# A change to a kernel

A Trainium2 kernel in raw Bass. Each change is traced through the code before it is run; then its result is given, and at the end why.

## The inputs

From the reference program:

~~~python
kernel_name = 'mk_perceiver_d1_seqx_r2_6412f3'
~~~

The reference program's inputs, by name, type and shape:

~~~text
x: float32 [1, 512, 1024]
ctx_512: float32 [1, 8192, 256]
L0_xattn_Wq: float32 [1024, 1024]
L0_xattn_Wkv_expand: float32 [2048, 256]
L0_xattn_Wout: float32 [1024, 1024]
L0_attn_w_gate: float32 [5632, 1024]
L0_attn_norm_gate: float32 [1024]
L0_attn_w_down: float32 [1024, 2816]
L0_attn_norm_down: float32 [2816]
L0_ffn_rms_weight: float32 [1024]
L0_ffn_router_w: float32 [1024, 8]
L0_ffn_w_gate: float32 [8, 1024, 512]
L0_ffn_w_up: float32 [8, 1024, 512]
L0_ffn_w_down: float32 [8, 512, 1024]
L0_ffn_sw_gate: float32 [1024, 512]
L0_ffn_sw_up: float32 [1024, 512]
L0_ffn_sw_down: float32 [512, 1024]
~~~

## The kernel

This version passes the check below. Parts that the changes do not touch are left out, as marked.

~~~python
from contextlib import ExitStack
import concourse.bass as bass
from concourse import mybir
P = 128
TOK, DM, LAT = 512, 1024, 256
NT = TOK // P
KD = DM // P
KL = LAT // P
NH, HD = 16, 64
NPAIR = NH // 2
FB, KB = 2816, 22
GC, GW = 11, 256
NE, FE, KE = 8, 512, 4
# ... lines 14 to 16 left out
NS = 3
R = 160
TAIL_R = R - P
MAXT = NS + NE + (2 * TOK - 1) // R
XT_TILES = MAXT + 2
HEAD = ((0, 0), (0, 1), (0, 2), (1, 0), (1, 1), (1, 2), (0, 3), (1, 3))
BLK0 = NS - 1
GATHER = (XT_TILES - BLK0) * R
DRAM_TILES = MAXT + NT + 2
NZERO = (XT_TILES - NS) * R // (P // 2)
TB = (0, 1)
# ... lines 28 to 34 stand in the diff
YB = ((6, 0), (1, 2), (4, 5), (3, 7))
ZB = (0, 1, 4, 3)
WQA = 6
WARM = 20
HGRP = ((0, 8), (8, 16), (16, 22))
WO_ORDER = (0, 1, 3, 2)
M_FIRST = (2, 3, 4, 5, 0, 1)
LAST = ((8, 0), (8, 1), (9, 0), (9, 1), (10, 0), (10, 1), (8, 2), (8, 3), (9, 2), (9, 3), (10, 2), (10, 3))
DORD = (0, 2, 1, 3, 4, 5, 6, 7, 8, 9, 10)
RORD = (0, 2, 1, 3, 4, 5, 6, 7, 8, 9, 10)
HTB = ((2, 3, 2), (2, 3, 2), (2, 3, 4), (5, 4, 2))
# ... lines 46 to 58 left out
def program(nc, x, ctxT, wv, wqk, wo, wbit, n_gate, n_down, n_rms, wrt, wmoe, out, rows_dram):
    es = ExitStack()
    with es:
# ... lines 62 to 148 left out
        last = Region(a.at)
        ZERO = last("ZERO", [P, DM // 2], f32)
# ... lines 151 to 165 left out
        TD2 = b("TD2", [P, KB - 16, DM], bf16)
        HQT = [b(f"HQT{s}", [P, KB, P], bf16) for s in range(2)]
# ... lines 168 to 180 left out
        WH, WL = [None] * 3, [None] * 3
        WH[1:] = [c(f"WH{m}", [P, RAW * 2], f32r) for m in (1, 2)]
        HTH = c("HTH", [P, KE, P], f32r)
        HTL = c("HTL", [P, KE, P], f32r)
        SI = c("SI", [P, FE], f32)
        XT = nc.alloc_sbuf_tensor_at("XT", [P, KD, TAIL_R], f32, offset=HTH.manual_sbuf_range[0] + 4 * KE * 2 * R)
        assert c.at == HB.manual_sbuf_range[0]
        WH[0] = c("WH0", [P, RAW * 2], f32r)
        WL[0] = c("WL0", [P, RAW * 2], f32r)
        EX = c("EX", [P, KD, 2, R], f32r)
# ... lines 191 to 196 left out
        WL[1:] = [c(f"WL{m}", [P, RAW * 2], f32r) for m in (1, 2)]
# ... lines 198 to 202 left out
        HE = Region(a.at)("HE", [P, FE], f32)
# ... lines 204 to 219 left out
        H3T = [r(f"H3T{t}", [P, KD, P], f32) for t in range(2)]
        H3T += [nc.alloc_sbuf_tensor_at(f"H3T{t}", [P, KD, P], f32, offset=T.manual_sbuf_range[0])
# ... lines 222 to 228 left out
        bank = [BK[i // 3][:, i % 3 * 512:i % 3 * 512 + 512] if i < 6 else BK[i - 4][:, :] for i in range(8)]
        S = {}
        def s(name):
            if name not in S:
                S[name] = sem(name)
            return S[name]
        for n in ("const", "v_eps", "sqrt", "ln",
                  "x_in0", "x_in1", "x_in2", "x_in3", "ctx_in", "ctx_in2", "norm_in",
                  "xn", "xn_a", "wq_pe", "xt_pe", "xt_hi", "xt_lo", "ct_hi", "ct_lo", "wv_hi", "wv_lo", "v_pe", "v_ev", "wv_in",
                  "wq_hi", "wq_a", "q_pe", "k_pe", "q_hi", "q_lo", "k_hi", "k_lo", "vp_hi", "vp_lo", "s_pe",
                  "nmax", "exp", "rsum", "pn", "t_pe", "pt_hi", "pt_lo", "av_pe", "ot_hi", "ot_lo",
# ... lines 240 to 246 stand in the diff
            s(n)
        in_a = [sem(f"raw_a{j}") for j in range(5)]
        free_a = [sem(f"free_a{j}") for j in range(5)]
        in_x = [sem(f"raw_x{j}") for j in range(2)]
        sum_x = [sem(f"sum_x{j}") for j in range(2)]
        in_b = [sem(f"raw_b{j}") for j in range(4)]
        in_c = [sem(f"raw_c{j}") for j in range(6)]
        free_c = [sem(f"free_c{j}") for j in range(6)]
        blk = es.enter_context(nc.Block())
        def r3(ap, n):
            return ap.rearrange("p (a b) -> p a b", a=n)
        def three(e, dst, pairs, first, last):
            m, n = None, len(pairs)
            for i, (sh, sl, mh, ml) in enumerate(pairs):
                for j, (st, mv) in enumerate(((sh, mh), (sh, ml), (sl, mh))):
                    m = e.matmul(dst, st, mv, start=first and i == 0 and j == 0, stop=last and i == n - 1 and j == 2)
            return m
        def highs(e, dst, pairs, first=True):
            for i, (sh, mh, ml) in enumerate(pairs):
                e.matmul(dst, sh, mh, start=first and i == 0, stop=False)
# ... lines 267 to 290 left out
        def group_of(e, gi):
            e_n = CNT[0:1, bass.ds(gi, 1)] if not isinstance(gi, int) else CNT[0:1, gi:gi + 1]
            e_t = CNT[0:1, bass.ds(gi + 10, 1)] if not isinstance(gi, int) else CNT[0:1, gi + 10:gi + 11]
            return e.value_load(e_n, min_val=1, max_val=NT), e.value_load(e_t, min_val=NS, max_val=MAXT - 1)
        def waits(e, *pairs):
            at = [(s(n) if isinstance(n, str) else n, v if isinstance(v, int) else e.snap(v)) for n, v in pairs]
            for sm, v in at:
                e.wait_ge(sm, v)
# ... lines 299 to 334 left out
        def _(e):
# ... lines 336 to 425 left out
            def group_loads(gi, first):
                for j in (1, 2, 3, 0, 4, 5) if first else range(6):
                    if first and j < 4:
                        e.wait_ge(s("ternd"), DORD.index((10, 5, 6, 7)[j]) + 1)
                    elif first:
                        e.wait_ge(s("d_pe"), 2 * NT)
                    else:
                        e.wait_ge(free_c[j], gi)
                    e.dma_start(RC[j][:, :], wmoe[bass.ds(gi * 6 + j, 1), :, :].rearrange("a p n -> p (a n)"))\
# ... lines 435 to 438 left out
            e.wait_ge(s("cnt"), 1)
            e.wait_ge(s("zero"), 16 * NZERO)
            e.wait_ge(s("h3"), NT)
            total = e.value_load(CNT[0:1, 31:32], min_val=NS + NE, max_val=MAXT)
            row = e.snap((total - BLK0) * R)
            e.dma_start(rows_dram[bass.ds(row, P), :], H3[:, NS, :]).then_inc(s("x_in3"), 16)
# ... lines 445 to 452 left out
            e.wait_ge(s("et_lo"), 3 * NS + 1)
            e.dma_start(XY[XTAIL, :], rows_dram[2 * R + P:3 * R, :]).then_inc(s("e_in"), 16)
            def store(t):
                row, tail = e.snap((t - NS) * R), e.snap((t - NS) * R + P)
                waits(e, ("ys_a", t + 1), ("ys_d", t + 1), ("y_st", t * 32 + 32))
                e.dma_start(rows_dram[bass.ds(row, P), :], YS[:, :]).then_inc(s("y_st"), 16)
                e.dma_start(rows_dram[bass.ds(tail, TAIL_R), :], XY[YTAIL, :]).then_inc(s("y_st"), 16)
            def tile(t):
                row, tail = e.snap((t - NS + 3) * R), e.snap((t - NS + 3) * R + P)
                store(t)
                e.wait_ge(s("et_pe"), t * 2 + 4)
                e.dma_start(XG[:, :], rows_dram[bass.ds(row, P), :]).then_inc(s("e_in"), 16)
                e.dma_start(XY[XTAIL, :], rows_dram[bass.ds(tail, TAIL_R), :]).then_inc(s("e_in"), 16)
            with e.Fori(1, NE) as gi:
                group_loads(gi + 1, False)
                n, t0 = group_of(e, gi)
                with e.Fori(0, n) as i:
                    tile(t0 + i)
            for j in range(6):
                e.wait_ge(free_c[j], NE + 1)
# ... lines 473 to 477 left out
            waits(e, ("y_st", total * 32 + 64), ("e_in", total * 32 + 64))
# ... lines 479 to 488 left out
        def _(e):
# ... lines 490 to 505 left out
            def zero_rows(half):
                src = rows_dram[bass.ds(half * (P // 2) + R * (NS - BLK0), P // 2), :]
                e.dma_start(src.rearrange("a (u v) -> (a u) v", u=2), ZERO[:, :]).then_inc(s("zero"), 16)
# ... lines 509 to 542 left out
            def wo_lo(m):
                e.wait_ge(s("wo_hi"), WO_ORDER.index(m) + 1)
                e.tensor_tensor(WOL[m][:, :, :], r3(RA[WO_SLOTS[m]][:, :], 2), WOH[m][:, :, :].bitcast(f32),
# ... lines 546 to 560 left out
            own["pool"] = Own(e, "pself")
            def newton(n):
# ... lines 563 to 566 left out
                for step in range(3):
# ... lines 568 to 571 left out
                    if step < 2:
# ... lines 573 to 586 left out
            e.wait_ge(s("slots"), 1)
            e.wait_ge(s("h3"), NT)
            e.wait_ge(s("zero"), 16 * NZERO)
            for k in range(2):
                for t in range(NT):
                    e.indirect_dma_start(rows_dram[0:GATHER, :], bass.IndirectOffsetOnAxis(ap=SLOT[:, k, t:t + 1], axis=0),
                                         H3[:, t, :], None).then_inc(s("scat"), 16)
            e.wait_ge(s("scat"), 16 * 2 * NT)
            e.sem_inc(s("rows"), 1)
            with e.Fori(2, NE + 1) as gi:
                waits(e, ("m_hi", gi * 6 + 6))
                at = slice(RAW, 2 * RAW)
                e.tensor_tensor(WL[2][:, at], RC[5][:, :], WH[2][:, at].bitcast(f32), ALU.subtract).then_inc(free_c[5], 1)
            for j in range(4):
                e.wait_ge(free_c[j], NE + 2)
# ... lines 602 to 608 left out
        def _(e):
# ... lines 610 to 627 left out
            def rows_t_lo(t):
                for q in range(2):
                    n = 2 * t + q
                    e.wait_ge(s("xt_hi"), n + 1)
                    e.tensor_tensor(XTL[:, 4 * q:4 * q + 4, t * P:t * P + P], r3(bank[2 + n % 4], 4),
# ... lines 633 to 694 left out
            def wo_lo(m):
                e.wait_ge(s("wo_hi"), WO_ORDER.index(m) + 1)
                e.tensor_tensor(WOL[m][:, :, :], r3(RA[WO_SLOTS[m]][:, :], 2), WOH[m][:, :, :].bitcast(f32),
# ... lines 698 to 783 left out
            def block_stats(u, t, n, at, width):
                waits(e, ("h", n + 9))
                e.bn_stats(BH[:, t, bass.ds(u, 1), :].rearrange("p a b -> p (a b)"), HB[:, t, bass.ds(at, width)])\
                    .then_inc(s("hst"), 1)
            def unit_max(u, at, width, t0=0, t1=NT):
                waits(e, ("hnd", u * 4 + t1))
# ... lines 790 to 868 left out
            def hidden_integers(t, k0=0, k1=KB):
# ... lines 870 to 874 left out
            def second_residual(t):
# ... lines 876 to 880 left out
                ins.then_inc(s("x3"), 1)
            def split(gi, m, qs=(0, 1)):
                for q in qs:
                    j = 2 * m + q
                    e.wait_ge(s("m_hi"), gi * 6 + (M_FIRST[j] if isinstance(gi, int) and gi == 1 else j) + 1)
                    e.tensor_tensor(WL[m][:, q * RAW:q * RAW + RAW], RC[j][:, :],
                                    WH[m][:, q * RAW:q * RAW + RAW].bitcast(f32), ALU.subtract)\
                        .then_inc(free_c[j], 1)
            def rows_lo(t):
                for q in range(2):
                    e.wait_ge(s("et_hi"), t * 3 + q + 1)
                    e.tensor_tensor(EX[:, 4 * q:4 * q + 4, 1, 0:P], r3(bank[4 + q], 4),
                                    EX[:, 4 * q:4 * q + 4, 0, 0:P].bitcast(f32), ALU.subtract).then_inc(s("et_lo"), 1 + q)
            def tail_rows(t, to=XT):
                waits(e, ("e_in", t * 32 + 32))
                for j in range(4):
                    at = slice(TAIL_R * j, TAIL_R * j + TAIL_R)
                    ins = e.transpose(to[at, :, :], r3(XY[XTAIL, :], KD)[:, :, at])
                ins.then_inc(s("et_lo"), 1)
            def first_rows_lo():
                e.wait_ge(s("et_hi"), NS * 3 + 1)
                e.tensor_tensor(EX[:, :, 1, P:R], XT0[:, :, :], EX[:, :, 0, P:R].bitcast(f32), ALU.subtract)
                for q in range(2):
                    ks = slice(4 * q, 4 * q + 4)
                    e.wait_ge(s("x_in1"), 17 + q)
                    e.tensor_tensor(EX[:, ks, 1, 0:P], r3(bank[TB_FIRST[q]], 4), XH0[:, ks, :].bitcast(f32),
                                    ALU.subtract).then_inc(s("et_lo"), 1)
            def routed_lo(t, at=TB):
                for q in range(2):
                    ks = slice(4 * q, 4 * q + 4)
                    e.wait_ge(s("et_hi"), t * 3 + q + 1)
                    ins = e.tensor_tensor(EX[:, ks, 1, 0:P], r3(bank[at[q]], 4), EX[:, ks, 0, 0:P].bitcast(f32), ALU.subtract)
                    if q == 0:
                        ins.then_inc(s("et_lo"), 1)
                e.wait_ge(s("et_hi"), t * 3 + 3)
                e.tensor_tensor(EX[:, :, 1, P:R], XT[:, :, :], EX[:, :, 0, P:R].bitcast(f32), ALU.subtract)\
                    .then_inc(s("et_lo"), 1)
            def gate_sum(t, q):
                waits(e, ("gate_a", t * 3 + q + 1))
                v = SR[:, 2 * q:2 * q + 2, :]
                e.tensor_tensor(v, routed_columns(2 * q, 2, 0), v, ALU.add).then_inc(s("hsum"), 1)
            def routed_product(t):
                waits(e, ("gate_a", t * 3 + 3))
                for n, (f, m) in enumerate(((0, 2), (2, 1), (3, 1))):
                    waits(e, ("up_pe", t * 4 + f + m))
# ... lines 926 to 928 left out
                    waits(e, ("hsum", t * 5 + n + 3))
# ... lines 930 to 934 left out
            def routed_hidden_lo(t, q):
                ks = slice(2 * q, 2 * q + 2)
                e.wait_ge(s("ht_hi"), t * 2 + q + 1)
                e.tensor_tensor(HX[:, ks, R:R + TAIL_R], SR[:, ks, P:R], HX[:, ks, P:R].bitcast(f32), ALU.subtract)
                e.tensor_tensor(HX[:, ks, R + TAIL_R:2 * R], SR[:, ks, 0:P], HX[:, ks, 0:P].bitcast(f32), ALU.subtract)\
                    .then_inc(s("ht_lo"), 1)
            def hidden_product(t):
                waits(e, ("gate_a", t * 3 + 3), ("up_pe", t * 4 + 4))
# ... lines 943 to 945 left out
                if isinstance(t, int) and t == 0:
                    e.wait_ge(s("pos_pe"), 1)
                    e.tensor_copy(POS[:, :], bank[7][:, 64:104]).then_inc(s("pos_rd"), 1)
            def hidden_lo(t, hi=HTH, lo=HTL):
                for q in range(2):
                    e.wait_ge(s("ht_hi"), t * 2 + q + 1)
                    e.tensor_tensor(lo[:, 2 * q:2 * q + 2, :], r3(bank[6 + q][:, 0:256], 2),
# ... lines 953 to 956 left out
            def shared_tile(t):
                hidden(t)
                rows_lo(t + 1)
            def shared_result(t, n, at=2):
                waits(e, ("y2_pe", n + 2))
                for q in range(2):
                    v = XRES[:, t, q * 512:q * 512 + 512]
                    ins = e.tensor_tensor(v, bank[at + q], v, ALU.add)
                ins.then_inc(s("ys_d"), 1)
            def result(t):
                waits(e, ("y2_pe", t + 1), ("y_st", t * 32 + 32))
                e.tensor_copy(YS[:, 512:1024], bank[AB[1]])
                waits(e, ("ys_a", t + 1))
                for q in range(2):
# ... lines 971 to 979 stand in the diff
                e.sem_inc(s("v_eps"), 1)
                veps[0] += 1
                o(e.scalar_tensor_tensor(out=H3[:, t, :], in0=XRES[:, t, :], scalar=col(1)[:, one], in1=NR[:, :],
                                         op0=ALU.add, op1=ALU.mult))
                inv_sqrt(e, col(2)[:, one], col(3)[:, one], col(5)[:, one], veps[0])
                e.sem_inc(s("ln"), 1)
            for n in range(6):
                last_block(n)
                last_stats(n)
                if n == 2:
# ... lines 990 to 1003 left out
            for ks in HGRP:
                hidden_integers(1, *ks)
# ... lines 1006 to 1017 left out
            down_clamp(9)
            last_maximum(4, 2, 8 * GW, 3 * GW, 27)
            down_clamp(10)
            hidden_scale(2, 8, 5)
            for ks in HGRP:
                hidden_integers(2, *ks)
            down_scale(0)
            second_residual(0)
            down_scale(2)
            hidden_integers(3)
            e.wait_ge(s("x3"), 1)
            e.wait_ge(s("nr_in"), 16)
            router_rows(0)
            for t in range(1, NT):
# ... lines 1032 to 1047 stand in the diff
            e.wait_ge(s("lg_pe"), NT)
            e.wait_ge(s("zero"), 16 * NZERO)
            e.tensor_copy(HE[0:8, :], bank[7][0:8, :]).then_inc(s("lgs"), 1)
            split(0, 2, (1,))
            e.wait_ge(s("lgt_pe"), 1)
            o(e.tensor_copy(LG[:, :, :], bank[7][:, 0:32].rearrange("p (a b) -> p a b", a=NT)))
            for t in range(NT):
                ins = e.max(M8[:, t, :], LG[:, t, :])
            o(ins)
            for t in range(NT):
                ins = e.max_index(I8[:, t, :], M8[:, t, :], LG[:, t, :])
            o(ins)
            o(e.tensor_copy(I8F[:, :, :], I8[:, :, :]))
            e.tensor_tensor(E1[:, :, :], M8[:, :, 1:2], M8[:, :, 0:1], ALU.subtract).then_inc(s("top"), 1)
# ... lines 1062 to 1067 left out
            e.wait_ge(s("pos_rd"), 1)
# ... lines 1069 to 1080 left out
            e.tensor_copy(CNT[:, :], CTF[0:1, :]).then_inc(s("cnt"), 1)
# ... lines 1082 to 1089 left out
            e.tensor_scalar(SLOT[:, :, :].rearrange("p a b -> p (a b)"), SLF[:, :], float(-BLK0 * R), None, ALU.add)\
                .then_inc(s("slots"), 1)
            e.sem_inc(s("ys_d"), NS - 1)
            e.wait_ge(s("e1"), 1)
# ... lines 1094 to 1097 left out
            rows_lo(2)
            shared_result(0, NS - 1)
            split(1, 2)
            tail_rows(NS, XT0)
            split(1, 0, (0,))
            first_rows_lo()
            hidden_product(NS - 1)
            split(1, 0, (1,))
# ... lines 1106 to 1108 left out
            split(1, 1)
# ... lines 1110 to 1118 left out
            def split_most(gi):
                for m in range(3):
                    split(gi, m, (0, 1) if m < 2 else (0,))
            e.wait_ge(s("cnt"), 1)
            with e.Fori(1, NE) as gi:
                n, t0 = group_of(e, gi)
                with e.Fori(0, n) as i:
                    tile(t0 + i)
                split_most(gi + 1)
# ... lines 1128 to 1131 left out
            split(NE + 1, 0)
            result(total)
            split(NE + 1, 1)
            split(NE + 1, 2)
# ... lines 1136 to 1147 left out
            waits(e, ("ys_d", total + 2))
            routed(1)
            routed(2, "ys_d")
            waits(e, ("ys_d", total + 3), ("y2_pe", total + 3))
# ... lines 1152 to 1157 left out
            waits(e, ("y2_pe", total + 4))
# ... lines 1159 to 1164 left out
        def _(e):
            e.preload_act_table(ACT.Sqrt)
            def context_hi(m):
                e.wait_ge(s(("ctx_in", "ctx_in2")[m]), 16)
                e.activation(CTH[:, m, :], CTX[:, m, :], ACT.Copy).then_inc(s("ct_hi"), 1)
            def value_weights(m, q):
                e.wait_ge((s("wv_in"), in_a[0])[m], 16)
                cs = slice(q * 512, q * 512 + 512)
                e.activation(WVH[:, m, cs], RA[0][:, m * DM + q * 512:m * DM + q * 512 + 512], ACT.Copy)\
# ... lines 1174 to 1180 left out
            def v_evac(n):
                q, t = 1 - n // NT, n % NT
                e.wait_ge(s("v_pe"), n + 1)
                e.activation(V[:, t, q * 512:q * 512 + 512], bank[VB[q][t]], ACT.Copy).then_inc(s("v_ev"), 1)
# ... lines 1185 to 1188 left out
            def xt_evac(t):
                for q in range(2):
                    n = 2 * t + q
                    e.wait_ge(s("xt_pe"), n + 1)
                    e.activation(XTH[:, 4 * q:4 * q + 4, t * P:t * P + P], r3(bank[2 + n % 4], 4), ACT.Copy)\
# ... lines 1194 to 1197 left out
            for q, at in enumerate((slice(0, WQA * P), slice(WQA * P, STRIP))):
                if q == 0:
                    e.wait_ge(in_x[1], 16)
                e.activation(WQH[:, :, :].rearrange("p a b -> p (a b)")[:, at], RX[1][:, at], ACT.Copy)\
# ... lines 1202 to 1212 left out
            def absum_kept(j, chunk, n, last):
                if last:
                    e.wait_ge(*last)
# ... lines 1216 to 1218 left out
            def k_split(c):
                e.wait_ge(s("k_pe"), c + 1)
                e.activation(KH[:, :], bank[7], ACT.Copy).then_inc(s("k_hi"), 1)
            def q_split(c):
                e.wait_ge(s("q_pe"), c + 1)
                e.activation(QH[:, :], bank[6], ACT.Copy, scale=HD ** -0.5).then_inc(s("q_hi"), 1)
            def values_hi(c):
                e.activation(VH[:, :, 0:3:2, :], V[:, :, bass.ds(c * P, P)].rearrange("p t (a b) -> p t a b", a=2),
                             ACT.Copy).then_inc(s("vp_hi"), 1)
# ... lines 1228 to 1235 left out
            def probs_hi(c):
                for h in range(2):
                    e.wait_ge(s("t_pe"), c * 2 + h + 1)
                    e.activation(PTH[h][:, :], STR[h][:, 0:STRIP], ACT.Copy).then_inc(s("pt_hi"), 1)
            def out_hi(c):
                e.wait_ge(s("av_pe"), c + 1)
                e.activation(OTH[:, bass.ds(c, 1), :].rearrange("p a n -> p (a n)"), bank[7], ACT.Copy)\
# ... lines 1243 to 1254 left out
            def wo_hi(m):
                j = WO_SLOTS[m]
                e.wait_ge(in_a[j], 16 * WO_IN[m])
                e.activation(WOH[m][:, :, :], r3(RA[j][:, :], 2), ACT.Copy).then_inc(s("wo_hi"), 1)
# ... lines 1259 to 1290 left out
            def rows_out(t):
                e.wait_ge(s("zt_pe"), t + 1)
                e.activation(XQ[:, :, t * P:t * P + P], r3(bank[ZB[t]].bitcast(bf16), 8), ACT.Copy)\
                    .then_inc(s("xq"), 1)
            def rounded(j, use):
                if not isinstance(use, int) or use:
                    e.wait_ge(in_b[j], use * 16)
                e.activation(RB16[j], RB[j][:, :], ACT.Copy, scale=SW[:, 0:1]).then_inc(s("rnd"), 1)
            def rounded_down(i):
# ... lines 1300 to 1304 left out
                e.activation(raw[:, :].bitcast(i16)[:, 0:RAW], raw[:, :], ACT.Copy, scale=SW[:, 1:2])\
# ... lines 1306 to 1333 left out
            def head_block(n):
# ... lines 1335 to 1337 left out
                elif n == 0:
# ... lines 1339 to 1349 left out
            def gate_block(c, t):
                n = 4 * c + t
                waits(e, ("g_pe", n + 2), ("h", n + 5))
# ... lines 1353 to 1370 left out
            def last_block(n):
                c, t = LAST[n]
                waits(e, ("g_pe", 32 + n + 2), ("h", 8 + 32 + n - 4 + 1))
# ... lines 1374 to 1379 left out
            def hidden_t(t, qs=(0, 1, 2)):
                for q in qs:
                    k0, k1 = HGRP[q]
                    e.wait_ge(s("ht_pe"), 3 * t + q + 1)
                    e.activation(HQT[(t + 1) % 2][:, k0:k1, :], r3(bank[HTB[t][q]].bitcast(bf16)[:, 0:P * (k1 - k0)], k1 - k0),
                                 ACT.Copy).then_inc(s("hqt"), 1)
            def split(gi, t0, ms=(0, 1, 2), qs=(0, 1)):
                for m in ms:
                    if t0 is not None:
                        e.wait_ge(s(("gate_pe", "up_pe", "y2_pe")[m]), t0 + 1 if m == 2 else t0 * (2, 4)[m])
                    for q in qs:
                        e.wait_ge(in_c[2 * m + q], gi * 16 + 16)
                        e.activation(WH[m][:, q * RAW:q * RAW + RAW], RC[2 * m + q][:, :], ACT.Copy)\
                            .then_inc(s("m_hi"), 1)
            def router_root(t):
                root(e, col(2)[:, t:t + 1], col(3)[:, t:t + 1])
            def router_scale(t):
                e.wait_ge(s("ln"), t + 2)
                e.activation(H3[:, t, :], H3[:, t, :], ACT.Copy, scale=col(5)[:, t:t + 1]).then_inc(s("h3"), 1)
            def router_rows(t):
# ... lines 1400 to 1407 stand in the diff
            hidden_t(0, (2,))
            e.wait_ge(s("ternd"), DORD.index(3) + 1)
            hidden_t(1)
            rounded_down(8)
            rounded_down(9)
            rounded_down(10)
            hidden_t(2)
# ... lines 1415 to 1423 stand in the diff
                    e.activation(EX[:, 4 * q:4 * q + 4, 0, 0:P], r3(bank[4 + q], 4), ACT.Copy).then_inc(s("et_hi"), 1 + q)
            def first_rows_hi():
                e.wait_ge(s("et_lo"), NS * 3 + 1)
                e.activation(EX[:, :, 0, P:R], XT0[:, :, :], ACT.Copy).then_inc(s("et_hi"), 1)
                for q in range(2):
                    e.wait_ge(s("et_pe"), NS * 2 + q + 1)
                    e.activation(XH0[:, 4 * q:4 * q + 4, :], r3(bank[TB_FIRST[q]], 4), ACT.Copy).then_inc(s("x_in1"), 1)
                e.wait_ge(s("up_pe"), NS * 4)
                for q in range(2):
                    e.wait_ge(s("et_lo"), NS * 3 + 2 + q)
                    e.activation(EX[:, 4 * q:4 * q + 4, 0, 0:P], r3(bank[TB_FIRST[q]], 4), ACT.Copy).then_inc(s("et_hi"), 1)
            def routed_hi(t, at=TB):
                for q in range(2):
                    e.wait_ge(s("et_pe"), t * 2 + q + 1)
# ... lines 1438 to 1456 stand in the diff
                for q in range(2):
                    ins = e.activation(XY[YTAIL, q * 512:q * 512 + 512], bank[6 + q][XTAIL, :], ACT.Copy)
                ins.then_inc(s("ys_a"), 1)
            def hidden(t, n, hi=HTH):
                e.wait_ge(s("gate_pe"), t * 2 + 2)
                e.activation(SI[:, :], bank[0], ACT.Silu).then_inc(s("gate_a"), 3)
                if n == NS - 1:
                    split(1, NS, (0,))
                    first_rows_hi()
                for q in range(2):
                    e.wait_ge(s("ht2_pe"), n * 2 + q + 1)
                    e.activation(hi[:, 2 * q:2 * q + 2, :], r3(bank[6 + q][:, 0:256], 2), ACT.Copy)\
                        .then_inc(s("ht_hi"), 1)
                if n < NS - 1:
                    rows_hi(t + 1)
            def tile(t):
                result(t)
                for q in range(2):
                    waits(e, ("gate_pe", t * 2 + q + 1))
                    e.activation(SR[:, 2 * q:2 * q + 2, :], routed_columns(2 * q, 2, 1), ACT.Copy)\
                        .then_inc(s("gate_a"), 1)
                for q in range(2):
                    ks = slice(2 * q, 2 * q + 2)
                    waits(e, ("hsum", t * 5 + q + 1))
                    ins = e.activation(SR[:, ks, :], SR[:, ks, :], ACT.Silu)
                ins.then_inc(s("gate_a"), 1)
                for q in range(2):
                    ks = slice(2 * q, 2 * q + 2)
                    e.wait_ge(s("eh"), t * 2 + q + 1)
                    e.activation(HX[:, ks, 0:R], SR[:, ks, :], ACT.Copy).then_inc(s("ht_hi"), 1)
                routed_hi(t + 1)
            hidden(0, 0)
            e.wait_ge(s("top"), 1)
            e.activation(WT[:, 1, :], E1[:, :, :].rearrange("p a b -> p (a b)"), ACT.Exp).then_inc(s("e1"), 1)
            hidden(1, 1, HT1H)
            split(1, NS, (2,))
# ... lines 1493 to 1495 left out
            split(1, NS, (1,))
            e.wait_ge(s("ys_d"), NS)
            e.wait_ge(s("ht_lo"), 2 * NS)
            e.wait_ge(s("cnt"), 1)
            with e.Fori(1, NE) as gi:
                n, t0 = group_of(e, gi)
                with e.Fori(0, n) as i:
                    tile(t0 + i)
                split(gi + 1, t0 + n)
# ... lines 1505 to 1508 left out
            split(NE + 1, total, (0,))
            split(NE + 1, total, (1,), (0,))
            result(total)
            split(NE + 1, total, (1,), (1,))
            split(NE + 1, total, (2,))
            hidden(total, NS)
        @blk.tensor
        def _(e):
# ... lines 1517 to 1553 left out
            def part(ks, hi, lo, at):
                return [(WQH[:, at + k, :], WQL[:, at + k, :], hi[:, k, :], lo[:, k, :]) for k in ks]
# ... lines 1556 to 1569 left out
            def scores(c):
                for h in range(2):
                    for col, n, first in MBLK:
                        e.matmul(STR[h][:, col:col + n], IDB[:, :], MASK[:, 0:n], start=first, stop=False,
# ... lines 1574 to 1595 left out
            def attend(c, more):
# ... lines 1597 to 1599 left out
                for n, (V1, P1, h) in enumerate(((VH, PTH, 0), (VL, PTH, 0), (VH, PTH, 1), (VL, PTH, 1),
# ... lines 1601 to 1603 left out
                    elif n > 3:
# ... lines 1605 to 1622 left out
            def wout(t, q, ks, first, last):
                cs = slice(q * 512, q * 512 + 512)
                return three(e, bank[YB[t][q]],
                             [(OTH[:, k, t * P:t * P + P], OTL[:, k, t * P:t * P + P],
                               WOH[k // 2][:, k % 2, cs], WOL[k // 2][:, k % 2, cs]) for k in ks], first, last)
# ... lines 1628 to 1697 left out
            def down_part(t, q, k0, k1):
                for k in range(k0, k1):
                    m = e.matmul(bank[DB[t][q]], HQT[(t + 1) % 2][:, k, :],
                                 (TD1[:, k, :] if k < 16 else TD2[:, k - 16, :])[:, q * 512:q * 512 + 512],
                                 start=k == 0, stop=k == KB - 1)
                if k1 == KB:
                    m.then_inc(s("d_pe"), 1)
# ... lines 1705 to 1710 left out
            down_part(0, 0, 0, 6)
            hidden_t(0, (2,))
            down_ready(3)
            down_part(0, 0, 6, 8)
            down_part(0, 1, 0, 8)
            hidden_t(1)
            for q in range(2):
                e.wait_ge(s("h"), 8 + 32 + LAST.index((9, 2 + q)) + 1)
                down_part(1, q, 0, 8)
            for k0, i in ((8, 5), (12, 7)):
                down_ready(i)
                for q in range(2):
                    down_part(0, q, k0, k0 + 4)
            e.wait_ge(s("hqt"), 5)
            for q in range(2):
                down_part(1, q, 8, 16)
            down_ready(9)
            for q in range(2):
                down_part(0, q, 16, 20)
            down_ready(10)
            for q in range(2):
                down_part(0, q, 20, KB)
            down_part(1, 0, 16, KB)
            hidden_t(2, (0,))
            down_part(1, 1, 16, KB)
            e.wait_ge(s("h"), 8 + 44)
            hidden_t(2, (1, 2))
            e.wait_ge(s("x3"), 1)
            for g, ks in enumerate(HGRP):
                e.wait_ge(s("hqt"), 7 + g)
                down_part(2, 0, *ks)
# ... lines 1742 to 1765 stand in the diff
                m.then_inc(s("lg_pe"), 1)
            def logits_t():
                e.wait_ge(s("lgs"), 1)
                for t in range(NT):
                    m = e.transpose(bank[7][:, 8 * t:8 * t + 8], HE[0:8, t * P:t * P + P], IDF[0:8, 0:8])
                m.then_inc(s("lgt_pe"), 1)
            def ranks():
                e.wait_ge(s("slots_m"), 1)
                for t in range(NT):
                    for u in range(t + 1):
                        e.matmul(bank[7][:, 64 + 8 * t:72 + 8 * t], (TRI if u == t else ONEB)[:, :], MSB[:, u, :],
                                 start=u == 0, stop=u == t)
                for t in range(NT):
                    m = e.matmul(bank[7][:, 96:104], ONEB[:, :], MSB[:, t, :], start=t == 0, stop=t == NT - 1)
                m.then_inc(s("pos_pe"), 1)
            def rows_t(q, rows, at=(4, 5)):
                for k in range(4):
                    cs = slice((4 * q + k) * P, (4 * q + k + 1) * P)
                    m = e.transpose(bank[at[q]][:, k * P:k * P + P], rows[:, cs], IDF[:, :])
                m.then_inc(s("et_pe"), 1)
            def routed_rows(t, at=TB):
# ... lines 1787 to 1804 stand in the diff
                    if k == 4:
                        e.wait_ge(free_c[3], 1)
                    e.matmul(bank[1], EX[:, k, 1, 0:P], WH[1][:, k * FE:k * FE + FE], start=k == 0, stop=False)
                e.wait_ge(s("ys_d"), NS)
                routed_rows(NS, TB_FIRST)
                e.wait_ge(s("cnt"), 1)
                tiles_first.append(e.value_load(CNT[0:1, 1:2], min_val=1, max_val=NT))
                for k in range(KD):
                    e.matmul(bank[1], EX[:, k, 0, 0:P], WH[1][:, k * FE:k * FE + FE], start=False, stop=False)
                    m = e.matmul(bank[1], EX[:, k, 0, 0:P], WL[1][:, k * FE:k * FE + FE], start=False, stop=k == KD - 1)
# ... lines 1815 to 1824 stand in the diff
                    for q in range(2):
                        if m or q:
# ... lines 1827 to 1839 stand in the diff
                    waits(e, ("ys_a", t + 1), ("ys_d", t + 1), (free_c[4], gi + 1), (free_c[5], gi + 1))
                    kept_result(HT1H, HT1L, 2)
                if n == 0:
                    ranks()
                for h in range(2):
                    e.wait_ge(s("eh"), t * 2 + h + 1)
                    if h == 1 and n == 0:
                        e.wait_ge(s("pos_rd"), 1)
                    for k in (2 * h, 2 * h + 1):
                        m = e.transpose(bank[6 + h][:, k % 2 * P:k % 2 * P + P], HE[:, k * P:k * P + P], IDF[:, :])
# ... lines 1850 to 1852 left out
                elif n < NS - 1:
                    rows_t(1, H3[:, n + 1, :])
                    if n == 0:
                        waits(e, ("ht_hi", 2), (free_c[4], 1), (free_c[5], 1))
                    first_result(n)
            def tails(h, rows=None):
# ... lines 1859 to 1863 left out
                for q in range(2):
                    for k in (2 * h, 2 * h + 1):
                        n = 4 * q + 2 * (k % 2)
                        if k:
                            e.matmul(bank[6 + q][XTAIL, :], HX[:, k, P:R], WL[2][:, down_at(k, q)], start=False, stop=False)
                            row_block(n)
                        mm = e.matmul(bank[6 + q][0:2 * TAIL_R, :], HX[:, k, P:R + TAIL_R], WH[2][:, down_at(k, q)],
                                      start=k == 0, stop=k == KE - 1)
                        row_block(n if k == 0 else n + 1)
                        if k == 0:
                            e.matmul(bank[6 + q][XTAIL, :], HX[:, k, P:R], WL[2][:, down_at(k, q)], start=False, stop=False)
                            row_block(n + 1)
                return mm
            def gate_halves():
                for f in range(2):
                    for k in range(KD):
                        at = slice(k * FE + f * P, k * FE + f * P + P)
                        e.matmul(bank[GBK[f]][:, 0:2 * R], WH[0][:, at], EX[:, k, :, :].rearrange("p a b -> p (a b)"),
                                 start=k == 0, stop=False)
                for f in range(2):
                    for k in range(4):
                        at = slice(k * FE + f * P, k * FE + f * P + P)
                        e.matmul(bank[GBK[f]][:, 0:R], WL[0][:, at], EX[:, k, 0, :], start=False, stop=False)
            def gate_rest():
                for f in range(2):
                    for k in range(4, KD):
                        at = slice(k * FE + f * P, k * FE + f * P + P)
                        mm = e.matmul(bank[GBK[f]][:, 0:R], WL[0][:, at], EX[:, k, 0, :], start=False, stop=k == KD - 1)
                mm.then_inc(s("gate_pe"), 1)
            def routed_tile(t, gi):
                waits(e, ("et_lo", t * 3 + 3), (free_c[0], gi + 1), ("m_hi", gi * 6 + 2))
                gate_halves()
                waits(e, (free_c[1], gi + 1))
                gate_rest()
                for m in range(2):
                    if m:
                        waits(e, (free_c[2], gi + 1), (free_c[3], gi + 1))
                    for f in range(2 - 2 * m, KE):
                        if m and f % 2 == 0:
                            waits(e, ("hsum", t * 5 + f // 2 + 1))
                        for k in range(KD):
                            at = slice(k * FE + f * P, k * FE + f * P + P)
                            if k == KD - 1:
                                e.matmul(bank[GBK[f]][:, 0:R], WL[m][:, at], EX[:, k, 0, :], start=False, stop=False)
                            mm = e.matmul(bank[GBK[f]][:, 0:2 * R], WH[m][:, at],
                                          EX[:, k, :, :].rearrange("p a b -> p (a b)"), start=k == 0, stop=k == KD - 1)
                            if k < KD - 1:
                                e.matmul(bank[GBK[f]][:, 0:R], WL[m][:, at], EX[:, k, 0, :], start=False, stop=False)
                        if m:
                            mm.then_inc(s("up_pe"), 1)
                        elif f % 2:
                            mm.then_inc(s("gate_pe"), 1)
                waits(e, ("hsum", t * 5 + 3), ("ht_lo", t * 2 + 1), ("ys_a", t + 1), ("ys_d", t + 1), (free_c[4], gi + 1),
                      ("e_in", t * 32 + 64))
                tails(0, XG)
                for q in range(2):
                    highs(e, bank[AB[q]], [(HX[:, k, 0:P], WH[2][:, down_at(k, q)], WL[2][:, down_at(k, q)]) for k in (0, 1)])
                waits(e, ("ht_hi", t * 2 + 2), (free_c[5], gi + 1))
                for q in range(2):
                    highs(e, bank[AB[q]], [(HX[:, k, 0:P], WH[2][:, down_at(k, q)], WL[2][:, down_at(k, q)]) for k in (2, 3)],
                          False)
                e.wait_ge(s("ht_lo"), t * 2 + 2)
                for q in range(2):
                    lows(e, bank[AB[q]], [(HX[:, k, R + TAIL_R:2 * R], WH[2][:, down_at(k, q)]) for k in range(KE)])
# ... lines 1928 to 1939 left out
            def y_high(h, q, hi=HTH):
                return [(hi[:, k, :], WH[2][:, down_at(k, q)], WL[2][:, down_at(k, q)]) for k in (2 * h, 2 * h + 1)]
            def y_low(q, lo=HTL):
                return [(lo[:, k, :], WH[2][:, down_at(k, q)]) for k in range(KE)]
# ... lines 1944 to 1946 left out
                        highs(e, bank[to + q], y_high(h, q, hi), h == 0)
                    m = lows(e, bank[to + q], y_low(q, lo))
                m.then_inc(s("y2_pe"), 1)
            def last_result(t):
                kept_result(HTKH, HTKL, 4)
                waits(e, ("ys_d", t + 2), ("ht_hi", t * 2 + 2))
                for q in range(2):
                    for h in range(2):
                        highs(e, bank[2 + q], y_high(h, q), h == 0)
                    if q == 0:
# ... lines 1957 to 1964 stand in the diff
            e.wait_ge(s("et_hi"), NS * 3 + 3)
            e.wait_ge(s("m_hi"), 10)
            with e.Fori(0, tiles_first[0]) as i:
                routed_tile(i + NS, 1)
            with e.Fori(2, NE) as gi:
                n, t0 = group_of(e, gi)
                with e.Fori(0, n) as i:
                    routed_tile(t0 + i, gi)
            n, t0 = group_of(e, NE)
            with e.Fori(0, n) as i:
# ... lines 1975 to 2022 left out
~~~

## The check

Each version is built for the chip and then run in the instruction-level simulator with its race detector on. The run must end, and the outputs must be finite and agree with the reference within bounds. A version can fail by a data race, a semaphore race, a deadlock, NaN or inf, wrong values, a read of memory that it has not written, or a refusal by the build. The simulator fills memory that was never written with NaN and refuses most reads of bytes that still belong to an earlier tile.

## Change 1, to the kernel above

~~~diff
--- before.py
+++ after.py
@@ -28,7 +28,7 @@
 TB_FIRST = (2, 5)
 GBK = (0, 1, 3, 4)
 AB = (2, 5)
-HB3 = ((4, 5), (6, 1), (2, 3), (6, 1))
+HB3 = ((4, 5), (6, 1), (4, 5), (6, 1))
 VB = ((6, 7, 0, 1), (2, 3, 4, 5))
 WO_SLOTS = (4, 3, 0, 2)
 WO_IN = (6, 8, 9, 8)
@@ -240,7 +240,7 @@
                   "nd_in", "nr_in", "gscale", "raw_d", "raw_8", "rnd_d", "ternd", "hst", "hmx", "wo_hi", "wo_d", "wo_p", "x2",
                   "y_tile", "hnd", "wsum", "wsum_pe", "wscale", "zq", "zt_pe", "xq",
                   "rnd", "tern_a", "tern", "g_pe", "silu", "h", "hq", "ht_pe", "hqt", "d_pe", "x3", "sh_last",
-                  "h3", "h3t_pe", "h3t_a", "h3t_d", "lg_pe", "lgs", "lgt_pe", "pos_rd", "top", "e1", "pos_pe", "cnt", "slots", "scat", "pself", "zero",
+                  "h3", "h3t_pe", "h3t_a", "lg_pe", "lgs", "lgt_pe", "pos_rd", "top", "e1", "pos_pe", "cnt", "slots", "scat", "pself", "zero",
                   "dself",
                   "slots_m", "rows", "y_all", "m_hi", "e_in", "et_pe", "et_hi", "et_lo", "gate_pe", "up_pe", "gate_a", "hsum", "eh", "ht2_pe",
                   "ht_hi", "ht_lo", "y2_pe", "ys_a", "ys_d", "y_st", "fin_in0", "fin_in1", "fin_in2", "fin_in3", "fin_b0", "fin_b1", "fin_b2", "fin_b3", "fin", "out"):
@@ -971,9 +971,6 @@
                     v = XY[YTAIL, q * 512:q * 512 + 512]
                     ins = e.tensor_tensor(v, bank[6 + q][YTAIL, :], v, ALU.add)
                 ins.then_inc(s("ys_d"), 1)
-            def router_evac(t):
-                e.wait_ge(s("h3t_pe"), 2 * t)
-                e.tensor_copy(H3T[t][:, 4:8, :], r3(bank[HB3[t][1]], 4)).then_inc(s("h3t_d"), 1)
             def router_rows(t):
                 one = slice(t, t + 1)
                 tile_stats(e, t, 1e-6)
@@ -1032,16 +1029,14 @@
                 if t == NT - 1:
                     split(0, 0, (0,))
                 second_residual(t)
-                if t == NT - 1:
-                    split(0, 0, (1,))
+                if t == NT - 2:
+                    e.wait_ge(s("h3t_a"), 2)
+                    rows_lo(0)
                 e.wait_ge(s("x3"), t + 1)
                 router_rows(t)
-            rows_lo(0)
-            router_evac(1)
-            router_evac(2)
+            split(0, 0, (1,))
             e.wait_ge(s("lg_pe"), 1)
             split(0, 1, (0,))
-            router_evac(3)
             e.wait_ge(s("lg_pe"), 2)
             split(0, 1, (1,))
             split(0, 2, (0,))
@@ -1400,8 +1395,10 @@
                 router_root(t)
                 router_scale(t)
             def router_evac(t):
-                e.wait_ge(s("h3t_pe"), 2 * t - 1)
-                e.activation(H3T[t][:, 0:4, :], r3(bank[HB3[t][0]], 4), ACT.Copy).then_inc(s("h3t_a"), 1)
+                for q in range(2):
+                    if t:
+                        e.wait_ge(s("h3t_pe"), 2 * t + q - 1)
+                    e.activation(H3T[t][:, 4 * q:4 * q + 4, :], r3(bank[HB3[t][q]], 4), ACT.Copy).then_inc(s("h3t_a"), 1)
             e.wait_ge(s("rnd_d"), RORD.index(3) + 1)
             hidden_t(0, (0, 1))
             rounded_down(7)
@@ -1415,9 +1412,6 @@
             router_root(0)
             hidden_t(3)
             router_scale(0)
-            router_rows(1)
-            split(0, None, (0,))
-            router_rows(2)
             def rows_hi(t):
                 for q in range(2):
                     e.wait_ge(s("et_pe"), t * 2 + q + 1)
@@ -1438,19 +1432,23 @@
                     e.activation(EX[:, 4 * q:4 * q + 4, 0, 0:P], r3(bank[at[q]], 4), ACT.Copy).then_inc(s("et_hi"), 1)
                 e.wait_ge(s("et_lo"), t * 3 + 1)
                 e.activation(EX[:, :, 0, P:R], XT[:, :, :], ACT.Copy).then_inc(s("et_hi"), 1)
+            router_root(1)
+            rows_hi(0)
+            router_evac(0)
+            router_scale(1)
+            split(0, None, (0,))
+            router_root(2)
+            router_evac(1)
+            router_scale(2)
             e.wait_ge(s("d_pe"), 2 * NT)
             split(0, None, (1,), (0,))
-            rows_hi(0)
-            for q in range(2):
-                e.activation(H3T[0][:, 4 * q:4 * q + 4, :], r3(bank[HB3[0][q]], 4), ACT.Copy).then_inc(s("h3t_a"), 1)
+            router_evac(2)
+            split(0, None, (1,), (1,))
             router_root(3)
-            router_evac(1)
-            split(0, None, (1,), (1,))
+            split(0, None, (2,), (0,))
             router_scale(3)
-            router_evac(2)
-            split(0, None, (2,), (0,))
+            split(0, None, (2,), (1,))
             router_evac(3)
-            split(0, None, (2,), (1,))
             def result(t):
                 waits(e, ("y2_pe", t + 1), ("y_st", t * 32 + 32), ("et_lo", t * 3 + 3))
                 e.activation(YS[:, 0:512], bank[AB[0]], ACT.Copy)
@@ -1742,24 +1740,22 @@
             hidden_t(3)
             down_part(2, 1, 0, KB)
             e.wait_ge(s("hqt"), 12)
-            for q in range(2):
-                down_part(3, q, 0, KB)
             def router_t(t):
                 e.wait_ge(s("h3"), t + 1)
-                if t in (1, 2):
-                    e.wait_ge(s("x3"), t + 2)
+                if t == 1:
+                    e.wait_ge(s("x3"), 3)
+                elif t == 2:
+                    e.wait_ge(s("et_lo"), 3)
+                    e.wait_ge(s("h3t_a"), 2)
                 elif t == 3:
-                    e.wait_ge(s("h3t_a"), 3)
-                    e.wait_ge(s("h3t_d"), 1)
+                    e.wait_ge(s("h3t_a"), 4)
                 for q in range(2):
                     for k in range(4):
                         m = e.transpose(bank[HB3[t][q]][:, k * P:k * P + P],
                                         H3[:, t, (4 * q + k) * P:(4 * q + k + 1) * P], IDF[:, :])
                     m.then_inc(s("h3t_pe" if t else "et_pe"), 1)
             def logits(t):
-                e.wait_ge(s("h3t_a"), t + 2)
-                if t:
-                    e.wait_ge(s("h3t_d"), t)
+                e.wait_ge(s("h3t_a"), 2 * t + 2)
                 for k in range(KD):
                     m = e.matmul(bank[7][0:8, t * P:t * P + P], WR[:, k, :], H3T[t][:, k, :],
                                  start=k == 0, stop=k == KD - 1)
@@ -1787,18 +1783,39 @@
                 waits(e, ("e_in", t * 32 + 32))
                 for q in range(2):
                     rows_t(q, XG, at)
-            def routing(step):
-                if step == (0, 0):
-                    logits(0)
-                elif step == (0, 1):
-                    logits(1)
-                    router_t(3)
-                elif step == (0, 2):
-                    logits(2)
-                    logits(3)
-                elif step == (1, 0):
-                    logits_t()
             tiles_first = []
+            def high_weights(m, row, ks, first, last):
+                for k in ks:
+                    ins = e.matmul(bank[m], EX[:, k, row, 0:P], WH[m][:, k * FE:k * FE + FE],
+                                   start=first and k == ks[0], stop=last and k == ks[-1])
+                return ins
+            def low_weights(m, ks, last):
+                for k in ks:
+                    ins = e.matmul(bank[m], EX[:, k, 0, 0:P], WL[m][:, k * FE:k * FE + FE],
+                                   start=False, stop=last and k == ks[-1])
+                return ins
+            def first_products():
+                e.wait_ge(s("et_hi"), 3)
+                e.wait_ge(s("et_lo"), 3)
+                e.wait_ge(s("m_hi"), 2)
+                high_weights(0, 1, range(KD), True, False)
+                high_weights(0, 0, range(KD), False, False)
+                for t in range(NT - 1):
+                    logits(t)
+                router_t(NT - 1)
+                for q in range(2):
+                    e.wait_ge(free_c[q], 1)
+                    ins = low_weights(0, range(4 * q, 4 * q + 4), q == 1)
+                ins.then_inc(s("gate_pe"), 2)
+                logits(NT - 1)
+                e.wait_ge(s("m_hi"), 4)
+                high_weights(1, 1, range(KD), True, False)
+                logits_t()
+                high_weights(1, 0, range(KD), False, False)
+                for q in range(2):
+                    e.wait_ge(free_c[2 + q], 1)
+                    ins = low_weights(1, range(4 * q, 4 * q + 4), q == 1)
+                ins.then_inc(s("up_pe"), 4)
             def last_up():
                 e.wait_ge(free_c[2], 1)
                 for k in range(KD):
@@ -1815,10 +1832,13 @@
                 m.then_inc(s("up_pe"), 4)
             def tile(t, n, gi):
                 more = n < NS
-                waits(e, ("et_hi", t * 3 + 3), (free_c[0], gi + 1))
+                if n == 0:
+                    first_products()
+                else:
+                    waits(e, ("et_hi", t * 3 + 3), (free_c[0], gi + 1))
                 if not more:
                     waits(e, ("et_lo", t * 3 + 3))
-                for m in range(2):
+                for m in range(2 if n else 0):
                     if m and n == NS - 1:
                         last_up()
                         continue
@@ -1827,13 +1847,9 @@
                             waits(e, (free_c[2 * m + q], gi + 1))
                         highs(e, bank[m], [(EX[:, k, 0, 0:P], WH[m][:, k * FE:k * FE + FE], WL[m][:, k * FE:k * FE + FE])
                                            for k in range(4 * q, 4 * q + 4)], q == 0)
-                        if n == 0:
-                            routing((m, q))
                     e.wait_ge(s("et_lo"), t * 3 + 3)
                     lows(e, bank[m], [(EX[:, k, 1, 0:P], WH[m][:, k * FE:k * FE + FE]) for k in range(KD)])\
                         .then_inc(s(("gate_pe", "up_pe")[m]), (2, 4)[m])
-                    if n == 0:
-                        routing((m, 2))
                 if n < NS - 1:
                     rows_t(0, H3[:, n + 1, :])
                 elif not more:
@@ -1957,8 +1973,11 @@
                         waits(e, ("ht_lo", t * 2 + 2))
                     m = lows(e, bank[2 + q], y_low(q))
                     m.then_inc(s(("y2_pe", "sh_last")[q]), 1)
-            for t in range(NT - 1):
-                router_t(t)
+            router_t(0)
+            down_part(3, 0, 0, KB)
+            router_t(1)
+            down_part(3, 1, 0, KB)
+            router_t(2)
             e.sem_inc(s("y2_pe"), NS)
             for t in range(NS):
                 tile(t, t, 0)
~~~

### Trace

1. Hunks in order.
- `HB3[2]` moves from banks (2, 3) to (4, 5), shared with tile 0.
- Semaphore `h3t_d` is removed.
- VectorE loses `router_evac`.
- VectorE: `rows_lo(0)` moves into the loop at t = 2 behind `h3t_a >= 2`; `split(0, 0, (1,))` moves after the loop.
- ScalarE `router_evac(t)` copies both halves, two increments of `h3t_a` per tile.
- ScalarE loses `router_rows(1)`, `split(0, None, (0,))`, `router_rows(2)` at the old place.
- ScalarE gets a new order of roots, scales, evacuations and splits.
- TensorE: `down_part(3, q)` removed; new waits in `router_t` and `logits`.
- TensorE: `routing` replaced by `first_products` on banks 0, 1, 6, 7.
- `tile` with n = 0 calls `first_products` and skips the m loop.
- Two `routing` calls removed.
- TensorE order: `router_t(0)`, `down_part(3, 0)`, `router_t(1)`, `down_part(3, 1)`, `router_t(2)`.

2. Counts. `h3t_a` has one producer, ScalarE: 1, 2 for tile 0; 3, 4; 5, 6; 7, 8. `logits(t)` waits 2t + 2 = 2, 4, 6, 8, the last half of its tile. `h3t_pe` reaches 1, 2 (t = 1), 3, 4, 5, 6; `router_evac` waits 2t + q − 1 = 1, 2; 3, 4; 5, 6, which match. `m_hi` order is unchanged: WH0 gives 1, 2; WH1 gives 3, 4; WH2 gives 5, 6. `free_c` increments stay one per j for gi = 0. `gate_pe` gains 2 and `up_pe` 4, as before. `d_pe` still ends at 8.

3. Deadlock, first stretch. `router_t(0)` waits `h3 >= 1`: ScalarE `router_scale(0)` waits `ln >= 2` from VectorE `router_rows(0)`, which follows `second_residual(0)`, needing only tile 0's down product. `router_t(1)` waits `h3 >= 2` and `x3 >= 3`. ScalarE: `router_root(1)` needs VectorE `router_rows(1)`, after `second_residual(1)`; `rows_hi(0)` needs `et_pe` 1, 2 from `router_t(0)`, already issued. VectorE `router_rows(1)` contains `inv_sqrt`, served by `router_root(1)`, which precedes everything blocking. `x3 >= 3` comes from `second_residual(2)`, whose down parts precede `router_t(0)`. No cycle.

4. Deadlock, second stretch. VectorE at t = 2 waits `h3t_a >= 2` and `et_hi` 1, 2 (value 3 after q = 1); both come before `router_scale(1)`. ScalarE `split(0, None, (0,))` waits `in_c[0], in_c[1] >= 16`; those loads are issued in lines left out, and the split stood before `router_rows(2)` in the old order too. `router_root(2)` needs VectorE `router_rows(2)`; `router_evac(1)` needs `router_t(1)`, free by step 3. `router_t(2)` waits `h3 >= 3`, `et_lo >= 3` (1 + 2 from `rows_lo(0)`), `h3t_a >= 2`, all reachable. ScalarE `d_pe >= 8` follows `down_part(3, 1)`, before `router_t(2)`. `router_evac(2)` waits `h3t_pe` 3, 4. `router_root(3)` needs VectorE `router_rows(3)`, after `split(0, 0, (0,))` (`m_hi >= 1`) and `second_residual(3)`. TensorE `logits(2)` waits `h3t_a >= 6`, then `router_t(3)` waits `h3 >= 4` from `router_scale(3)`. `free_c[1]` comes right after the VectorE loop. `free_c[2]` follows `lg_pe >= 1`, `free_c[3]` follows `lg_pe >= 2`. `logits_t` waits `lgs`: VectorE passes `split(0, 2, (0,))` (`m_hi >= 5`) and `lg_pe >= 4` from `logits(3)`, issued earlier. Every wait is met.

5. Banks 4 and 5, first use. Does `router_t(0)`, now ahead of `down_part(3, ·)`, overwrite something live? `HTB[3] = (5, 4, 2)` puts `hidden_t(3)` transposes there; `e.wait_ge(s("hqt"), 12)` stays before `router_t(0)` and closes ScalarE's reads. The value of `DB` is left out. What the waits show: `router_t(1)` on banks (6, 1) waits `x3 >= 3`, and the old `router_t(2)` on (2, 3) waited `x3 >= 4`, consistent with tile 3's down product in (2, 3), which the new `HB3[2]` avoids. Banks 2, 3 were last read by ScalarE's `hidden_t`, also under `hqt >= 12`.

6. Banks 4 and 5, readers. The Trainium skill, page "PSUM — Partial Sum Buffer", states that two engines on one bank and quadrant collide even when both read. ScalarE reads them in `rows_hi(0)` and `router_evac(0)`; VectorE's `rows_lo(0)` now waits `h3t_a >= 2`, attached to the last ScalarE read, plus `et_hi`. `router_evac(0)` has no wait of its own, but the `et_pe` waits of `rows_hi(0)` stand directly before it. `router_t(2)` overwrites after `et_lo >= 3` and `h3t_a >= 2`. `router_evac(2)` reads after `h3t_pe` 3, 4. The next writer, `rows_t(0, H3[:, 1, :])`, comes after `logits(2)`'s wait `h3t_a >= 6`. All accesses are chained.

7. Banks 6 and 1. `router_t(3)` overwrites after `h3t_a >= 4`, both halves of tile 1 read. Then `high_weights(1, 1, ...)` writes bank 1: does `router_evac(3)` still read it? `logits(NT - 1)` stands before it with `h3t_a >= 8`, which closes that. Bank 6 is next written by the `HE` transposes, later still.

8. Bank 0. `high_weights(0, 1, range(KD), True, False)` opens the group after `et_hi >= 3`, `et_lo >= 3`, `m_hi >= 2`: EX rows 0 and 1 and both halves of WH0 are written. An earlier down result in bank 0 from tiles 0 to 2 is covered by `x3 >= 3`; tile 3's `second_residual` is not waited on here, and its banks are inferred as (2, 3) in step 5. The interleaved `logits` write bank 7 and the transposes banks 6, 1, so bank 0's written bits survive. `low_weights` q = 0 reads WL0 columns k·512 for k = 0..3 after `free_c[0]`, q = 1 after `free_c[1]`. Terms: low·WH, high·WH, high·WL, the same three products; `stop` at k = 7 only.

9. Bank 1 group: start at the first matmul, `m_hi >= 4` for WH1, `free_c[2]`, `free_c[3]` for WL1. `logits_t` in between writes bank 7 only, after `lgs`.

10. Early SBUF writes. `rows_hi(0)` writes EX and `router_evac(0)`, `router_evac(1)` write `H3T[0]`, `H3T[1]` before `d_pe >= 8`, which formerly preceded them. Do they alias `TD1`, `TD2` or `HQT`, still read by `down_part(3, ·)`? EX lies after `assert c.at == HB.manual_sbuf_range[0]`, behind WH0 and WL0, which start at HB; WH0 was already written before that wait. EX starts 2 × WH-size past HB's start; what lies beneath, and region `r`, are in lines left out. WH1, allocated earlier in `c`, keeps its `d_pe` wait, and `H3T[2]`, `H3T[3]`, placed over other tensors, are written after it. HB's reader `hidden_integers(3)` precedes `router_rows(0)`, which `h3 >= 1` and `et_pe` carry to ScalarE.

11. Operands: ScalarE copies PSUM to fp32 SBUF with the shape the old first half used; the matmuls use f32r EX and WH/WL slices of 512 columns, one bank. Nothing references `h3t_d` or `routing` afterwards; ScalarE's `router_rows` merely goes unused.

12. Weighing. Counts agree, no cycle appears, and each reused bank has a closing wait. The riskiest printed access is `router_t(2)` overwriting banks 4, 5, closed by `e.wait_ge(s("et_lo"), 3)` and `e.wait_ge(s("h3t_a"), 2)`. The remaining doubt is the unseen aliasing of step 10 and the unseen `DB`, which would show as a data race. The forecast is a pass.

Verdict before the run: it passes the check (chance of passing: 77 in 100).

### Result

The version passed the check. It also gave the right result on a Trainium2 chip.

## Why change 1 passed

A near version failed with a data race:

~~~text
PsumBankConflict: PSUM bank conflict (core 0): DVE READ(BK3) and the earlier Activation READ(BK3) both use PSUM bank 4, partitions 0-31, and nothing orders them: the earlier instruction is Activation instruction #273 and engine DVE is only synchronized with Activation instructions through #270.
Prior Instruction I-2981 : ACT Activation out=[dt.float32@H3T0_172_set:[[1024, 128], [1, 512]]] in=[dt.float32@BK3_set+512:[[1536, 128], [1, 512]], 0, 1, 0] func=ActivationFunctionType.Copy  update:S[h3t_a]++1
[cut]
~~~

From that version to this one:

~~~diff
--- before.py
+++ after.py
@@ -1027,9 +1027,10 @@
             router_rows(0)
             for t in range(1, NT):
-                if t == NT - 2:
-                    rows_lo(0)
-                elif t == NT - 1:
+                if t == NT - 1:
                     split(0, 0, (0,))
                 second_residual(t)
+                if t == NT - 2:
+                    e.wait_ge(s("h3t_a"), 2)
+                    rows_lo(0)
                 e.wait_ge(s("x3"), t + 1)
                 router_rows(t)
@@ -1434,6 +1435,6 @@
             router_root(1)
             rows_hi(0)
+            router_evac(0)
             router_scale(1)
-            router_evac(0)
             split(0, None, (0,))
             router_root(2)
~~~

The weak spot is banks 4 and 5, which `router_t(0)` fills and two engines then read: ScalarE in `rows_hi(0)` and `router_evac(0)`, VectorE in `rows_lo(0)`. The rule comes from the Trainium skill, page "PSUM — Partial Sum Buffer": two engines on one bank and quadrant at once raise a collision, reads against reads included. The message agrees with it.

`rows_lo(0)` waits by itself only on `et_hi`, which `rows_hi(0)` raises, and that says nothing about `router_evac(0)`, issued later. In the near version `rows_lo(0)` ran with only those waits. The message names the ScalarE copy into `H3T0` from `BK3_set+512`, which is `bank[4]` and `HB3[0][0]`, updating `h3t_a`; VectorE was synchronized through #270, not #273. The VectorE read is likely `rows_lo(0)` at q = 0 on `bank[4 + q]`.

The line `e.wait_ge(s("h3t_a"), 2)` closes it: ScalarE alone raises `h3t_a`, and the values 1 and 2 are attached to the two copies of `router_evac(0)` from banks 4 and 5. Moving `router_evac(0)` ahead of `router_scale(1)` lets that count arrive earlier; the wait without that move, or without the move of `rows_lo(0)` behind `second_residual(t)`, is not run. The later overwrite by `router_t(2)` is held by `et_lo >= 3` and `h3t_a >= 2`.

The trace in hindsight. Step 6 decided it: it applied the read-against-read rule to banks 4 and 5 and named `h3t_a >= 2` before `rows_lo(0)`, the wait the near version lacked. Step 12 ranked the `router_t(2)` overwrite as the riskiest access, while the near run failed on the step 6 pair.

Steps 4, 5, 8 and 10 rested on left-out lines: the `in_c` loads, the value of `DB` with (2, 3) inferred for tile 3, and what lies under EX and region `r`. The passing run with the race detector settles that these raise no deadlock, bank conflict or aliasing race in the check; it does not give the value of `DB`.

To carry over. When a reordering moves a VectorE or ScalarE read of a PSUM bank, list every read of that bank by the other engine and check that each of them is ordered before or after the moved one, not only the one that produces the data; reads against reads collide too.
